# A change to a kernel

A Trainium2 kernel in raw Bass. Each change is traced through the code before it is run; then its result is given, and at the end why.

## The kernel

This version passes the check below. Parts that the changes do not touch are left out, as marked.

~~~python
import concourse.bass as bass
from concourse import mybir
from contextlib import ExitStack
F32 = mybir.dt.float32
F16 = mybir.dt.float16
# ... lines 6 to 11 stand in the diff
AX_X = mybir.AxisListType.X
P = 128
T = 1250
NT = 125
TILES = T // NT
CW = 418
CH = 3
TP = CW * CH
D = 768
FC = D // P
HALF = D // 2
EC = 160
EPS = 1e-5
NB0 = (2 * T // P + 8 + 1) // 2 * 2
NB1 = (2 * T // P + 16 + 1) // 2 * 2
BIG = -1.0e30
class Chain:
    def __init__(self, eng, sem, start=0):
        self.eng, self.sem, self.n = eng, sem, start
    def step(self, ins):
        self.n = self.n + 1
        return ins.then_inc(self.sem, 1)
    def wait(self):
        self.eng.wait_ge(self.sem, self.n)
    def then(self, ins):
        self.step(ins)
        self.wait()
class Kit:
    def __init__(self, nc, ctx):
        self.nc, self.ctx, self.sems, self.sem_ctx = nc, ctx, [], ctx
    def sb(self, name, shape, dt=F32, ctx=None):
        return (ctx or self.ctx).enter_context(self.nc.sbuf_tensor(name, shape, dt))
    def sem(self, name):
        handle = self.sem_ctx.enter_context(self.nc.semaphore(name))
        self.sems.append(handle)
        return handle
    def soft_sem(self, name):
        return self.ctx.enter_context(self.nc.semaphore(name))
    def clear_sems(self):
        with self.nc.Block(no_gpsimd_drain=True) as block:
            @block.gpsimd
            def _(pool):
                for handle in self.sems:
                    pool.sem_clear(handle)
        self.sems = []
# ... lines 57 to 60 left out
def ones_stage(k):
# ... lines 62 to 67 left out
    made, zeroed = k.sem("const_made"), k.sem("const_zeroed")
    with nc.Block(no_gpsimd_drain=True) as block:
# ... lines 70 to 79 left out
        def _(dve):
            nc.vector.memset(k.heads2[:], 0.0).then_inc(made, 1)
            nc.vector.memset(k.ones[:], 1.0).then_inc(made, 1)
            nc.vector.memset(k.avg[:], 1.0 / D).then_inc(made, 1)
            dve.wait_ge(made, 1)
            nc.vector.memset(k.heads2[0:64, 0:64], 1.0).then_inc(made, 1)
            nc.vector.memset(k.heads2[64:128, 64:128], 1.0).then_inc(made, 1)
def norm_nodes_stage(k, x_dram):
    nc, ps = k.nc, k.ps
# ... lines 89 to 91 left out
    with ExitStack() as ctx:
# ... lines 93 to 95 left out
        with nc.Block(no_gpsimd_drain=True) as block:
            @block.sync
            def _(sp):
                for g in range(2):
                    sp.dma_start(k.x_node[:, 5 * g:5 * g + 5, :],
                                 x_dram[625 * g:625 * g + 625, :].rearrange("(t p) d -> p t d", p=NT)).then_inc(loaded[g], 16)
# ... lines 102 to 131 left out
            def _(act):
                act.wait_ge(stats, 1)
                nc.scalar.activation(rstd[:], rstd[:], ACT.Sqrt).then_inc(rooted, 1)
                for c in range(FC):
                    g = 3 * (c % 2)
# ... lines 137 to 151 stand in the diff
                for j in range(4):
                    if j >= 2:
                        sp.wait_ge(kv_done, TILES * (j - 1))
                    sp.dma_start(wk[:, j % 2, :, :], w_kv[j]).then_inc(wl[j % 2], 16)
            @block.tensor
            def _(pe):
                for j in range(4):
                    pe.wait_ge(wl[j % 2], 16 * (j // 2 + 1))
                    for t in range(TILES):
# ... lines 161 to 163 left out
                        for c in range(FC):
                            mm = nc.tensor.matmul(ps[0:NT, n % 8, 0:HALF], k.nT[:, c, tile_cols(t)], wk[:, j % 2, c, :],
                                                  start=(c == 0), stop=(c == FC - 1))
# ... lines 167 to 172 stand in the diff
                    if n >= 2:
                        dve.wait_ge(kv_out, n - 1)
                    nc.vector.tensor_scalar(low[:, n % 2, :], ps[0:NT, n % 8, 0:HALF], 0.0, None, ALU.min).then_inc(kv_low, 1)
# ... lines 176 to 178 left out
                for n in range(2 * TILES, 4 * TILES):
                    j, t = n // TILES, n % TILES
                    dve.wait_ge(kv_done, n + 1)
# ... lines 182 to 190 stand in the diff
            def _(pe):
                for p in range(FC):
                    for t in range(TILES):
                        nc.tensor.matmul(ps[:, p, 0:P], kv[:, t, P * p:P * p + P], kv[:, t, D + P * p:D + P * p + P],
# ... lines 195 to 200 left out
            def _(dve):
                for p in range(FC):
                    dve.wait_ge(state, p + 1)
                    for h in range(2):
                        nc.vector.tensor_tensor(kvb[:, p, h * P:h * P + P], ps[:, p, h * P:h * P + P], k.heads2[:],
                                                ALU.mult).then_inc(masked, 1)
# ... lines 207 to 217 left out
                def _(sp):
                    for p in range(FC):
                        if p >= 2:
                            sp.wait_ge(q_done, p - 1)
                        sp.dma_start(wq[:, p % 2], w_q[p]).then_inc(q_in[p % 2], 16)
# ... lines 223 to 271 left out
                def _(act):
                    for p in range(FC):
                        act.wait_ge(q_low, p + 1)
                        nc.scalar.activation(qlow[:], qlow[:], ACT.Exp).then_inc(q_exp, 1)
def counts_stage(k, src_dram, dst_dram, dst_groups_dram):
    nc, ps = k.nc, k.ps
    U = 4
    NG = EC // U
# ... lines 280 to 286 left out
    with ExitStack() as ctx:
# ... lines 288 to 290 left out
        ge = k.sb("group_extrema", [NG, 2], F32, ctx=ctx)
# ... lines 292 to 301 left out
        st = k.sb("counts_rows", [NT, 2, TP], F32, ctx=ctx)
        far = k.sb("far_rows", [NT, TP], BF16, ctx=ctx)
        with nc.Block(no_gpsimd_drain=True) as block:
# ... lines 305 to 315 left out
            def _(pool):
                nc.gpsimd.memset(zero[:], 0.0).then_inc(row, 1)
                nc.gpsimd.iota(idx[:], [[1, TP]], base=0, channel_multiplier=0,
                               allow_small_or_imprecise_dtypes=True).then_inc(row, 1)
                pool.wait_ge(row, 2)
                nc.gpsimd.iota(gx[:], [[1, NG]], base=0, channel_multiplier=0,
                               allow_small_or_imprecise_dtypes=True).then_inc(row, 1)
            @block.vector
            def _(dve):
# ... lines 325 to 364 left out
                for g in range(PASSES):
                    first = dve.value_load(limi[0:1, 0, g:g + 1], min_val=0, max_val=NG - 1)
# ... lines 367 to 422 left out
            def _(act):
                for g in range(PASSES):
# ... lines 425 to 431 left out
                    for h in range(2):
                        t = 2 * g + h
                        for q in range(3):
# ... lines 435 to 437 left out
                            nc.scalar.activation(k.counts[:, 4 * q:4 * q + m, tile_cols(t)],
                                                 ps[0:NT, 6 + n % 2, 0:m * NT].rearrange("p (s n) -> p s n", s=m),
                                                 ACT.Copy).then_inc(placed, 1)
def aggregate_stage(k):
# ... lines 442 to 450 stand in the diff
                nc.scalar.activation(k.dinv[:], k.dinv[:], ACT.Sqrt).then_inc(rooted, 1)
# ... lines 452 to 457 stand in the diff
                dve.wait_ge(rooted, 1)
                nc.vector.reciprocal(k.dinv[:], k.dinv[:]).then_inc(inv, 1)
                dve.wait_ge(inv, 1)
                for t in range(TILES):
                    nc.vector.tensor_scalar(k.x_node[:, t, :], k.x_node[:, t, :], k.dinv[:, t:t + 1], None,
                                            ALU.mult).then_inc(scaled, 1)
# ... lines 464 to 490 left out
def project_stage(k, name, ins, w_dram, evacuate, extra_in=None):
    nc, ps = k.nc, k.ps
# ... lines 493 to 497 left out
        with nc.Block(no_gpsimd_drain=True) as block:
# ... lines 499 to 525 left out
            def _(dve):
                evacuate(dve, done, out)
def mix_project_stage(k, w_dram, bias_dram, x_dram):
    nc, ps = k.nc, k.ps
    x_in, b_in, badd = k.sem("x1_x"), k.sem("x1_bias"), k.sem("x1_bias_sum")
# ... lines 531 to 549 left out
def norm_stage(k, name):
    nc, ps = k.nc, k.ps
# ... lines 552 to 557 left out
        with nc.Block(no_gpsimd_drain=True) as block:
# ... lines 559 to 592 left out
def router_stage(k, name, E, rw_dram, rb_dram, renormalise, comb_dram, NB):
    nc, ps = k.nc, k.ps
    w_in, b_in, done, order, ex, turned, laid, stored = (k.sem(f"{name}_{x}") for x in (
        "w_in", "b_in", "scores", "order", "exp", "turned", "laid", "stored"))
    b0, cum, counted, consts = (k.sem(f"{name}_{x}") for x in ("neg", "one_hot", "counted", "consts"))
    with ExitStack() as ctx:
# ... lines 599 to 610 left out
        before = k.sb(f"{name}_before", [NT, NT], ctx=ctx)
        thr = k.sb(f"{name}_thr", [NT, TILES], ctx=ctx)
        bidx = k.sb(f"{name}_bidx", [NT, NB], ctx=ctx)
# ... lines 614 to 617 left out
        nblk = k.sb(f"{name}_nblk", [NT, E], ctx=ctx)
# ... lines 619 to 624 stand in the diff
                sp.dma_start(w[:], rw_dram).then_inc(w_in, 16)
                if rb_dram is not None:
                    sp.dma_start(rb[:], rb_dram.partition_broadcast(NT)).then_inc(b_in, 16)
# ... lines 628 to 669 left out
            def _(dve):
# ... lines 671 to 720 left out
                for e in range(E):
                    ch.then(nc.vector.tensor_tensor(start[:, e + 1:e + 2], start[:, e:e + 1], nblk[:, e:e + 1], ALU.add))
                ch.step(nc.vector.tensor_tensor(past[:], bidx[0:1, :].unsqueeze(2).broadcast_to([1, NB, E]),
                                                start[0:1, 1:E + 1].unsqueeze(1).broadcast_to([1, NB, E]), ALU.is_ge))
# ... lines 725 to 730 stand in the diff
                ch.wait()
                for j in range(2):
                    ch.step(nc.vector.tensor_reduce(row[:, j, :], hot[:, j], AX_X, ALU.add))
                ch.wait()
                ch.step(nc.vector.tensor_copy(k.slot[:], row[:]))
def scatter_stage(k, name, rows_dram):
    nc, ps = k.nc, k.ps
# ... lines 738 to 752 left out
            def _(act):
                for n in range(2 * TILES):
                    act.wait_ge(turned, n + 1)
                    nc.scalar.activation(node[:, n // 2, HALF * (n % 2):HALF * (n % 2) + HALF], ps[0:NT, n % 8, 0:HALF],
                                         ACT.Copy).then_inc(copied, 1)
# ... lines 758 to 765 left out
def combine_stage(k, name, rows_dram):
    nc, ps = k.nc, k.ps
    got = [k.soft_sem(f"{name}_got{h}") for h in range(4)]
    mixed, both, turned, added = (k.sem(f"{name}_{x}") for x in ("mixed", "both", "turned", "added"))
    with ExitStack() as ctx:
        y = k.sb(f"{name}_y", [NT, 4, 2, D], ctx=ctx)
        with nc.Block() as block:
# ... lines 773 to 798 left out
            def _(pe):
                for t in range(TILES):
                    pe.wait_ge(both, t + 1)
                    for h in range(2):
# ... lines 803 to 805 left out
                        for f in range(3):
# ... lines 807 to 816 stand in the diff
        "h_high", "h_split", "y_done", "y_out")}
    xl, wl, vl, st = ([k.sem(f"{name}_{n}{h}") for h in range(2)] for n in ("x_in", "w_in", "v_in", "stored"))
    with ExitStack() as ctx:
# ... lines 820 to 826 left out
        if gated:
            sg = k.sb(f"{name}_sg", [P, 256], ctx=ctx)
            hid = k.sb(f"{name}_hid", [P, 2, 256], ctx=ctx)
# ... lines 830 to 842 stand in the diff
        def count(j, h):
            return (j - h) * 8 + 16
        with nc.Block(no_gpsimd_drain=True) as block:
            @block.sync
# ... lines 847 to 859 stand in the diff
# ... lines 860 to 863 left out
                def turn_x(j, h):
                    pe.wait_ge(xl[h], count(j, h))
# ... lines 866 to 869 left out
                def product(j, h):
# ... lines 871 to 878 left out
# ... lines 879 to 884 stand in the diff
                                           (whi[:, h, c0:c0 + HALF], wlo[:, h, c0:c0 + HALF]), f, FC)
                        mm.then_inc(s["y_done"], 1)
                def turn_hidden(j, h):
                    pe.wait_ge(s["hidden"], j + 1)
                    ge(pe, s["h_split"], j)
                    for f in range(KH):
                        mm = nc.tensor.transpose(ps[:, 4, P * f:P * f + P], hid[:, h, P * f:P * f + P], k.ident[:])
                    mm.then_inc(s["h_turned"], 1)
                def result(j, h):
                    pe.wait_ge(s["h_split"], j + 1)
                    pe.wait_ge(s["v_split"], j + 1)
                    ge(pe, s["y_out"], j)
                    for f in range(KH):
                        for q in range(2):
                            c0 = W1 + D * f + HALF * q
                            mm = three(ps[:, 5 + q, 0:HALF], (hhi[:, f, :], hlo[:, f, :]),
# ... lines 901 to 917 stand in the diff
                    act.wait_ge(wl[h], count(j, h))
                    ge(act, s["h_done" if gated else "y_done"], j - 1)
                    nc.scalar.activation(whi[:, h, 0:W1], w[:, h, 0:W1], ACT.Copy).then_inc(s["w_high"], 1)
                def rest_high(j, h):
                    act.wait_ge(vl[h], count(j, h))
                    ge(act, s["y_done"], j - 1)
                    nc.scalar.activation(whi[:, h, W1:], w[:, h, W1:], ACT.Copy).then_inc(s["v_high"], 1)
                def x_high(j, h):
                    act.wait_ge(s["x_turned"], j + 1)
                    ge(act, s["h_done" if gated else "y_done"], j - 1)
                    nc.scalar.activation(xhi[:, h, :, :].rearrange("p (b f) n -> p b (f n)", b=2), ps[:, 0:2, 0:3 * P],
                                         ACT.Copy).then_inc(s["x_high"], 1)
                def y_out(j, h):
                    act.wait_ge(s["y_done"], j + 1)
                    ge(act, st[h], count(j, h) - 16)
                    b = 5 if gated else 2 + 2 * h
# ... lines 934 to 968 stand in the diff
                    dve.wait_ge(s["w_high"], j + 1)
                    nc.vector.tensor_tensor(wlo[:, h, 0:W1], w[:, h, 0:W1], whi[:, h, 0:W1].bitcast(F32), ALU.subtract)\
                        .then_inc(s["w_split"], 1)
                def rest_low(j, h):
                    dve.wait_ge(s["v_high"], j + 1)
                    nc.vector.tensor_tensor(wlo[:, h, W1:], w[:, h, W1:], whi[:, h, W1:].bitcast(F32), ALU.subtract)\
                        .then_inc(s["v_split"], 1)
                def x_low(j, h):
                    dve.wait_ge(s["x_high"], j + 1)
# ... lines 978 to 1004 stand in the diff
    with ExitStack() as ctx:
        eb = k.sb("rb_b", [E, D], ctx=ctx)
        ct = k.sb("rb_comb", [E, TP], ctx=ctx)
        with nc.Block(no_gpsimd_drain=True) as block:
            @block.sync
            def _(sp):
                sp.dma_start(eb[:], eb_dram).then_inc(eb_in, 16)
                sp.dma_start(ct[:], comb_dram[:, :]).then_inc(eb_in, 16)
# ... lines 1013 to 1022 left out
            def _(dve):
                for o in range(FC):
                    dve.wait_ge(done, o + 1)
                    g = 3 * (o % 2)
                    xo = k.xT[:, o, :].rearrange("p (c n) -> p c n", c=CH)
                    nc.vector.tensor_tensor(xo, xo, ps[:, g:g + CH, 0:CW], ALU.add).then_inc(out, 1)
def flow_attention_stage(k, w_qk, b_qk, w_v, b_v):
    nc, ps = k.nc, k.ps
# ... lines 1031 to 1037 left out
    with ExitStack() as ctx:
# ... lines 1039 to 1055 left out
        with nc.Block(no_gpsimd_drain=True) as block:
            @block.sync
            def _(sp):
                sp.dma_start(bqk[:], b_qk).then_inc(s["cols_in"], 16)
                for j in range(2 * FC):
                    if j >= 2:
                        sp.wait_ge(s["qk_done"], CH * (j - 1))
                    sp.dma_start(ws[:, j % 2], w_qk[j]).then_inc(wl[j % 2], 16)
# ... lines 1064 to 1089 left out
            def _(pe):
# ... lines 1091 to 1101 left out
                for j in range(2 * FC):
# ... lines 1103 to 1111 left out
                    if j >= 1:
# ... lines 1113 to 1125 stand in the diff
                    for side, src in ((0, qT), (1, kT)):
# ... lines 1127 to 1200 left out
            def _(dve):
# ... lines 1202 to 1217 left out
                nc.vector.reciprocal(fl[:, 1], fl[:, 3]).then_inc(s["flow1"], 1)
# ... lines 1219 to 1222 left out
                nc.vector.tensor_scalar(fl[:, 3], fl[:, 4], -1.0, 1.0, ALU.max, ALU.min).then_inc(s["flow2"], 1)
# ... lines 1224 to 1235 stand in the diff
                ch.then(nc.vector.tensor_tensor(fl[:, 4], fl[:, 3], tot[:, 1, :].unsqueeze(1).broadcast_to([NT, TILES, H]), ALU.mult))
                dve.wait_ge(s["v_out"], 2 * TILES)
                for t in range(TILES):
                    v3 = v_node[:, t, :].rearrange("p (h e) -> p h e", h=H)
                    nc.vector.tensor_tensor(v3, v3, fl[:, 4, t, :].unsqueeze(2).broadcast_to([NT, H, D // H]),
                                            ALU.mult).then_inc(s["vscaled"], 1)
# ... lines 1242 to 1251 left out
def flow_project_stage(k, w_dram, bias_dram):
    nc, ps = k.nc, k.ps
    wl = [k.sem(f"fp_weights{h}") for h in range(2)]
    done, gated, out, b_in, b2 = k.sem("fp_done"), k.sem("fp_gated"), k.sem("fp_out"), k.sem("fp_bias_in"), k.sem("fp_bias2")
# ... lines 1256 to 1259 left out
        with nc.Block(no_gpsimd_drain=True) as block:
            @block.sync
            def _(sp):
                sp.dma_start(bias[:], bias_dram).then_inc(b_in, 16)
                for o in range(FC):
                    if o >= 2:
                        sp.wait_ge(done, o - 1)
                    sp.dma_start(w[:, o % 2], w_dram[o]).then_inc(wl[o % 2], 16)
# ... lines 1268 to 1289 left out
            def _(dve):
                dve.wait_ge(b_in, 16)
                nc.vector.tensor_scalar(bias[:], bias[:], 2.0, None, ALU.mult).then_inc(b2, 1)
                for o in range(FC):
                    dve.wait_ge(gated, o + 1)
                    nc.vector.tensor_tensor(k.xT[:, o, :], k.xT[:, o, :], g_sb[:, o % 2, :], ALU.add).then_inc(out, 1)
def graph_layer(k, name, heads, F, w_dram, att_dram, b_dram, wide, h1_dram=None):
    nc, ps = k.nc, k.ps
    NF = F // P
    DEN = NF
    HB = 2 if wide else 1
    s = {n: k.sem(f"{name}_{n}") for n in (
        "h_done", "h_out", "al", "order", "as_diag", "as_row", "as_out", "far_read", "r_diag", "r_row", "r_out",
# ... lines 1303 to 1308 stand in the diff
        if wide:
# ... lines 1310 to 1314 left out
        al = k.sb(f"{name}_al", [NT, 2, 3, TILES], ctx=ctx)
# ... lines 1316 to 1330 stand in the diff
        with nc.Block(no_gpsimd_drain=True) as block:
            @block.sync
            def _(sp):
                def head_in(i):
                    if i >= 1:
                        sp.wait_ge(s["al"], 2 * TILES * i)
                    for j in range(2):
                        sp.dma_start(a_rows[:, j, :], att_dram[j, i].partition_broadcast(NT)).then_inc(at_in, 16)
                    if wide:
                        if i >= 1:
                            sp.wait_ge(s["h_done"], TILES * i)
# ... lines 1342 to 1347 stand in the diff
                    for t in range(TILES):
# ... lines 1349 to 1485 left out
            def _(dve):
# ... lines 1487 to 1527 left out
                def weights(i, c):
# ... lines 1529 to 1534 left out
                    for t in range(TILES + 2):
# ... lines 1536 to 1542 left out
                        if t >= 2:
                            m = n * TILES + t - 2
                            dve.wait_ge(s["exped"], m + 1)
                            nc.vector.tensor_tensor(pr[:, n % 2, t - 2, :], t1[:, m % 4, :], k.counts[:, t - 2, cols(c)],
                                                    ALU.mult).then_inc(s["p_made"], 1)
                            dve.wait_ge(s["p_made"], m + 1)
                def results(i, c):
                    n = CH * i + c
                    for f in range(NF):
                        m = NF * n + f
# ... lines 1553 to 1566 stand in the diff
                            dve.wait_ge(s["clipped"], 2 * m + 1)
                            nc.vector.tensor_scalar(o1[:, m % 2, :], o1[:, m % 2, :], b, 0.0, ALU.add, ALU.min).then_inc(s["clipped"], 1)
                            dve.wait_ge(s["elu_exp"], m + 1)
                            nc.vector.scalar_tensor_tensor(out=o2[:, m % 2, :], in0=o2[:, m % 2, :], scalar=-1.0, in1=o1[:, m % 2, :],
                                                           op0=ALU.add, op1=ALU.add).then_inc(s["result"], 1)
# ... lines 1572 to 1578 stand in the diff
                logits(0)
# ... lines 1580 to 1585 stand in the diff
                        logits(i + 1)
# ... lines 1587 to 1595 left out
    nc, ps = k.nc, k.ps
# ... lines 1597 to 1602 left out
        with nc.Block(no_gpsimd_drain=True) as block:
            @block.sync
            def _(sp):
                sp.dma_start(w[:], w_dram).then_inc(w_in, 16)
                for t in range(TILES):
                    if t >= 2:
                        sp.wait_ge(done, 2 * (t - 1))
                    sp.dma_start(h1[:, t % 2], h1_dram[:, :, tile_cols(t)].rearrange("c p n -> p c n")).then_inc(h_in[t % 2], 16)
# ... lines 1611 to 1624 left out
            def _(act):
                for n in range(2 * TILES):
                    act.wait_ge(done, n + 1)
                    nc.scalar.activation(k.h2[:, D * (n // 2) + HALF * (n % 2):D * (n // 2) + HALF * (n % 2) + HALF],
                                         ps[0:NT, n % 4, 0:HALF], ACT.Copy).then_inc(out, 1)
def shared_expert_stage(k, w13_dram, w2_dram, E):
    nc, ps = k.nc, k.ps
# ... lines 1632 to 1640 left out
        with nc.Block(no_gpsimd_drain=True) as block:
# ... lines 1642 to 1725 left out
    with k.nc.Block(no_gpsimd_drain=True) as block:
        @block.sync
        def _(sp):
            sp.dma_start(out_dram, src[:, :, 0:T]).then_inc(stored, 16)
            sp.wait_ge(stored, 16)
STOP = 99
def program(nc, a, out):
    with ExitStack() as ctx:
        k = Kit(nc, ctx)
        k.ps = ctx.enter_context(nc.psum_tensor("ps", [P, 8, 512], F32))
        k.sem_ctx = layer0 = ctx.enter_context(ExitStack())
        ones_stage(k)
# ... lines 1738 to 1753 stand in the diff
        out_f = out.rearrange("(c p) n -> p c n", p=P)
        def stop(n, src):
            if STOP == n:
# ... lines 1757 to 1813 stand in the diff
                    d = k.sb("dbg", [P, FC, TP], ctx=dbg)
                    move_stage(k, "dbg_in", d[:], h1_dram[0:FC].rearrange("c p n -> p c n"))
                    store_stage(k, d, out_f)
                return
            k.clear_sems()
# ... lines 1819 to 1852 stand in the diff
        @block.sync
        def _(sp):
            sp.dma_start(dst, src).then_inc(moved, 16)
            sp.wait_ge(moved, 16)
def kernel(**inputs):
# ... lines 1858 to 1873 left out
    def pairs(w1, w3):
# ... lines 1875 to 1907 left out
~~~

## The check

Each version is built for the chip and then run in the instruction-level simulator with its race detector on. The run must end, and the outputs must be finite and agree with the reference within bounds. A version can fail by a data race, a semaphore race, a deadlock, NaN or inf, wrong values, a read of memory that it has not written, or a refusal by the build. The simulator fills memory that was never written with NaN and refuses most reads of bytes that still belong to an earlier tile.

## Change 1, to the kernel above

~~~diff
--- before.py
+++ after.py
@@ -6,6 +6,7 @@
 F32R = mybir.dt.float32r
 BF16 = mybir.dt.bfloat16
 I32 = mybir.dt.int32
+I16 = mybir.dt.int16
 U32 = mybir.dt.uint32
 ACT = mybir.ActivationFunctionType
 ALU = mybir.AluOpType
@@ -137,15 +138,18 @@
                     act.wait_ge(turned, c + 1)
                     nc.scalar.activation(k.nT[:, c, 0:8 * NT].rearrange("p (b n) -> p b n", b=2), ps[:, g:g + 2, 0:4 * NT], ACT.Copy)
                     nc.scalar.activation(k.nT[:, c, 8 * NT:T], ps[:, g + 2, 0:2 * NT], ACT.Copy).then_inc(copied, 1)
-def linear_attention_stage(k, w_kv, w_q):
+def linear_attention_stage(k, w_kv, w_q, rows_dram):
     nc, ps = k.nc, k.ps
     wl = [k.sem(f"la_weights{h}") for h in range(2)]
+    cleared, zeroed = k.sem("rows_cleared"), k.sem("la_zeroed")
+    pairs = rows_dram.rearrange("(b p) n -> p b n", p=P)
     kv_done, kv_low, kv_exp, kv_out = k.sem("la_kv_done"), k.sem("la_kv_low"), k.sem("la_kv_exp"), k.sem("la_kv_out")
     with ExitStack() as ctx:
         kv = k.sb("la_kv", [NT, TILES, 2 * D], ctx=ctx)
         kvb = k.sb("la_kvb", [P, FC, 2 * P], ctx=ctx)
         wk = k.sb("la_w", [P, 2, FC, HALF], ctx=ctx)
         low = k.sb("la_low", [NT, 2, HALF], ctx=ctx)
+        zeros = k.attT[:].rearrange("p f n -> p (f n)")[:, 0:2 * D].rearrange("p (b n) -> p b n", b=2)
         with nc.Block(no_gpsimd_drain=True) as block:
             @block.sync
             def _(sp):
@@ -167,6 +171,7 @@
                         mm.then_inc(kv_done, 1)
             @block.vector
             def _(dve):
+                nc.vector.memset(zeros, 0.0).then_inc(zeroed, 1)
                 for n in range(2 * TILES):
                     j, t = n // TILES, n % TILES
                     dve.wait_ge(kv_done, n + 1)
@@ -182,9 +187,13 @@
                     nc.vector.tensor_copy(kv[:, t, HALF * j:HALF * j + HALF], ps[0:NT, n % 8, 0:HALF]).then_inc(kv_out, 1)
             @block.scalar
             def _(act):
+                act.wait_ge(zeroed, 1)
                 for n in range(2 * TILES):
                     act.wait_ge(kv_low, n + 1)
                     nc.scalar.activation(low[:, n % 2, :], low[:, n % 2, :], ACT.Exp).then_inc(kv_exp, 1)
+                    if n < NB1 // 2:
+                        act.dma_start(pairs[:, 2 * n:2 * n + 2, :], zeros).then_inc(cleared, 16)
+                act.wait_ge(cleared, 16 * (NB1 // 2))
         state, masked = k.sem("la_state"), k.sem("la_masked")
         with nc.Block(no_gpsimd_drain=True) as block:
             @block.tensor
@@ -442,9 +451,11 @@
     nc, ps = k.nc, k.ps
     rooted, inv, scaled, dg = k.sem("deg_root"), k.sem("deg_inverse"), k.sem("agg_scaled"), k.sem("agg_diag")
     rowd, rows_out, done, out = k.sem("agg_row"), k.sem("agg_row_out"), k.sem("agg_done"), k.sem("agg_out")
+    cast, kept = k.sem("counts_cast"), k.sem("counts_kept")
     with ExitStack() as ctx:
         dg_sb = k.sb("agg_diag", [NT, TILES, NT], ctx=ctx)
         dinvb = k.sb("dinv_rows", [P, TP], ctx=ctx)
+        whole = k.sb("counts_int", [NT, TILES, TP], I16, ctx=ctx)
         with nc.Block(no_gpsimd_drain=True) as block:
             @block.scalar
             def _(act):
@@ -452,6 +463,13 @@
                 act.wait_ge(rowd, 1)
                 nc.scalar.activation(dinvb[:, 0:1000].rearrange("p (b n) -> p b n", b=2), ps[:, 6:8, 0:500], ACT.Copy)
                 nc.scalar.activation(dinvb[:, 1000:T], ps[:, 5, 0:250], ACT.Copy).then_inc(rows_out, 1)
+                for t in range(TILES):
+                    nc.scalar.activation(whole[:, t, :], k.counts[:, t, :], ACT.Copy).then_inc(cast, 1)
+            @block.sync
+            def _(sp):
+                sp.wait_ge(cast, TILES)
+                sp.dma_start(k.counts_dram[:, :, :], whole[:]).then_inc(kept, 16)
+                sp.wait_ge(kept, 16)
             @block.vector
             def _(dve):
                 nc.vector.memset(dinvb[:, T:TP], 0.0)
@@ -619,6 +637,8 @@
         row = k.sb(f"{name}_row", [NT, 2, TILES], ctx=ctx)
         past = k.sb(f"{name}_past", [1, NB, E], ctx=ctx)
         bex = k.sb(f"{name}_bex", [1, NB], ctx=ctx)
+        half = k.sb(f"{name}_half", [1, NB // 2], ctx=ctx)
+        pairs = k.sb(f"{name}_pairs", [1, 1], ctx=ctx)
         with nc.Block(no_gpsimd_drain=True) as block:
             @block.sync
             def _(sp):
@@ -725,6 +745,9 @@
                 ch.then(nc.vector.tensor_scalar(nblk[:], start[:, 0:E], float(P), None, ALU.mult))
                 ch.step(nc.vector.tensor_reduce(bex[:], past[:], AX_X, ALU.add))
                 ch.then(nc.vector.tensor_tensor(pos[:], pos[:], nblk[:].unsqueeze(1).broadcast_to([NT, TILES, E]), ALU.add))
+                ch.then(nc.vector.tensor_scalar(half[:], bidx[0:1, 0:NB:2], start[0:1, E:E + 1], None, ALU.is_lt))
+                ch.then(nc.vector.tensor_reduce(pairs[:], half[:], AX_X, ALU.add))
+                ch.step(nc.vector.tensor_scalar(k.more_pairs[:], pairs[:], -3.0, 0.0, ALU.add, ALU.max))
                 ch.step(nc.vector.tensor_scalar(k.block_expert[:, 0:NB], bex[:], float(E - 1), None, ALU.min))
                 for j in range(2):
                     ch.step(nc.vector.tensor_tensor(hot[:, j], hot[:, j], pos[:], ALU.mult))
@@ -807,10 +830,10 @@
                             mm = nc.tensor.transpose(ps[:, n % 8, NT * f:NT * f + NT], y[:, t % 4, 0, P * (3 * h + f):P * (3 * h + f) + P],
                                                      k.ident[0:NT, 0:NT])
                         mm.then_inc(turned, 1)
-def block_stage(k, name, NB, E, w_dram, x_rows, y_rows, gated):
+def block_stage(k, name, NB, E, w_dram, rows_dram, gated):
     nc, ps = k.nc, k.ps
     WC = FC * D
-    W1 = FC * 512 if gated else WC
+    W1 = FC * 512 if gated else WC // 2
     KH = 2
     s = {n: k.sem(f"{name}_{n}") for n in (
         "x_turned", "x_high", "x_split", "w_high", "w_split", "v_high", "v_split", "h_done", "sig", "u1", "hidden", "h_turned",
@@ -830,13 +853,17 @@
             hhi = k.sb(f"{name}_hh", [P, KH, P], F32R, ctx=ctx)
             hlo = k.sb(f"{name}_hl", [P, KH, P], F32R, ctx=ctx)
         def run(eng, step):
+            more = eng.value_load(k.more_pairs[0:1, 0:1], min_val=0, max_val=NB // 2 - 3)
             for j in range(4):
                 step(j, j % 2, False)
-            with eng.Fori(2, NB // 2 - 1) as i:
+            with eng.Fori(2, more + 2) as i:
                 for h in range(2):
                     step(2 * i + h, h, False)
             for h in range(2):
-                step(NB - 2 + h, h, h == 1)
+                step(2 * more + 4 + h, h, h == 1)
+            return 2 * more + 5
+        def first(j):
+            return isinstance(j, int) and j == 0
         def ge(eng, sem, value):
             if not isinstance(value, int) or value > 0:
                 eng.wait_ge(sem, value)
@@ -847,13 +874,12 @@
             def _(sp):
                 def step(j, h, last):
                     ge(sp, s["x_turned"], j - 1)
-                    sp.dma_start(x[:, h, :], x_rows[bass.ds(j * P, P), :]).then_inc(xl[h], 16)
+                    sp.dma_start(x[:, h, :], rows_dram[bass.ds(j * P, P), :]).then_inc(xl[h], 16)
                     e = sp.value_load(k.block_expert[0:1, bass.ds(j, 1)], min_val=0, max_val=E - 1)
                     ge(sp, s["w_split"], j - 1)
                     sp.dma_start(w[:, h, 0:W1], w_dram[bass.ds(e, 1), :, 0:W1].rearrange("e p n -> (e p) n")).then_inc(wl[h], 16)
-                    if gated:
-                        ge(sp, s["v_split"], j - 1)
-                        sp.dma_start(w[:, h, W1:], w_dram[bass.ds(e, 1), :, W1:].rearrange("e p n -> (e p) n")).then_inc(vl[h], 16)
+                    ge(sp, s["v_split"], j - 1)
+                    sp.dma_start(w[:, h, W1:], w_dram[bass.ds(e, 1), :, W1:].rearrange("e p n -> (e p) n")).then_inc(vl[h], 16)
                 run(sp, step)
             @block.tensor
             def _(pe):
@@ -879,6 +905,8 @@
                     else:
                         ge(pe, s["y_out"], j - 1)
                         for f in range(FC):
+                            if D * f == W1:
+                                pe.wait_ge(s["v_split"], j + 1)
                             for q in range(2):
                                 c0 = D * f + HALF * q
                                 mm = three(ps[:, 2 + 2 * h + q, 0:HALF], (xhi[:, h, f, :], xlo[:, h, f, :]),
@@ -901,17 +929,18 @@
                                        (whi[:, h, c0:c0 + HALF], wlo[:, h, c0:c0 + HALF]), f, KH)
                     mm.then_inc(s["y_done"], 1)
                 def step(j, h, last):
-                    product(j, h)
-                    if gated and not (isinstance(j, int) and j == 0):
-                        result(j - 1, 1 - h)
+                    if gated and not first(j):
+                        turn_hidden(j - 1, 1 - h)
                     if not last:
                         turn_x(j + 1, 1 - h)
-                    if gated:
-                        turn_hidden(j, h)
+                    product(j, h)
+                    if gated and not first(j):
+                        result(j - 1, 1 - h)
                 turn_x(0, 0)
-                run(pe, step)
+                j = run(pe, step)
                 if gated:
-                    result(NB - 1, 1)
+                    turn_hidden(j, 1)
+                    result(j, 1)
             @block.scalar
             def _(act):
                 def weights_high(j, h):
@@ -934,35 +963,39 @@
                     nc.scalar.activation(y[:, h, :].rearrange("p (b n) -> p b n", b=2), ps[:, b:b + 2, 0:HALF],
                                          ACT.Copy).then_inc(s["y_out"], 1)
                     act.wait_ge(s["y_out"], j + 1)
-                    act.dma_start(y_rows[bass.ds(j * P, P), :], y[:, h, :]).then_inc(st[h], 16)
+                    act.dma_start(rows_dram[bass.ds(j * P, P), :], y[:, h, :]).then_inc(st[h], 16)
+                def hidden_high(j):
+                    act.wait_ge(s["h_turned"], j + 1)
+                    ge(act, s["y_done"], j)
+                    nc.scalar.activation(hhi[:].rearrange("p f n -> p (f n)"), ps[:, 4, 0:256], ACT.Copy).then_inc(s["h_high"], 1)
                 def step(j, h, last):
+                    if gated and not first(j):
+                        hidden_high(j - 1)
                     if not last:
+                        x_high(j + 1, 1 - h)
                         weights_high(j + 1, 1 - h)
                     if gated:
+                        rest_high(j, h)
                         act.wait_ge(s["h_done"], j + 1)
                         ge(act, s["u1"], j)
                         nc.scalar.activation(sg[:], ps[:, 2 + h, 0:256], ACT.Sigmoid).then_inc(s["sig"], 1)
-                        if not (isinstance(j, int) and j == 0):
+                        if not first(j):
                             y_out(j - 1, 1 - h)
-                    if not last:
-                        x_high(j + 1, 1 - h)
-                        if gated:
+                    else:
+                        if not last:
                             rest_high(j + 1, 1 - h)
-                    if gated:
-                        act.wait_ge(s["h_turned"], j + 1)
-                        ge(act, s["y_done"], j)
-                        nc.scalar.activation(hhi[:].rearrange("p f n -> p (f n)"), ps[:, 4, 0:256], ACT.Copy).then_inc(s["h_high"], 1)
-                    else:
                         y_out(j, h)
+                x_high(0, 0)
                 weights_high(0, 0)
-                x_high(0, 0)
+                if not gated:
+                    rest_high(0, 0)
+                j = run(act, step)
                 if gated:
-                    rest_high(0, 0)
-                run(act, step)
-                if gated:
-                    y_out(NB - 1, 1)
+                    hidden_high(j)
+                    y_out(j, 1)
                 for h in range(2):
-                    act.wait_ge(st[h], 16 * (NB // 2))
+                    act.wait_ge(st[h], 8 * (j + 1))
+                    nc.scalar.activation(y[:, h, 0:1], y[:, h, 0:1], ACT.Copy)
             @block.vector
             def _(dve):
                 def weights_low(j, h):
@@ -978,27 +1011,31 @@
                     nc.vector.tensor_tensor(xlo[:, h, :, :].rearrange("p (b f) n -> p b (f n)", b=2), ps[:, 0:2, 0:3 * P],
                                             xhi[:, h, :, :].rearrange("p (b f) n -> p b (f n)", b=2).bitcast(F32),
                                             ALU.subtract).then_inc(s["x_split"], 1)
+                def hidden_low(j):
+                    dve.wait_ge(s["h_high"], j + 1)
+                    nc.vector.tensor_tensor(hlo[:].rearrange("p f n -> p (f n)"), ps[:, 4, 0:256],
+                                            hhi[:].rearrange("p f n -> p (f n)").bitcast(F32), ALU.subtract).then_inc(s["h_split"], 1)
                 def step(j, h, last):
+                    if gated and not first(j):
+                        hidden_low(j - 1)
                     if not last:
+                        x_low(j + 1, 1 - h)
                         weights_low(j + 1, 1 - h)
                     if gated:
+                        rest_low(j, h)
                         dve.wait_ge(s["sig"], j + 1)
                         nc.vector.tensor_tensor(hid[:, h, :], ps[:, 2 + h, 0:256], sg[:], ALU.mult).then_inc(s["u1"], 1)
                         dve.wait_ge(s["u1"], j + 1)
                         nc.vector.tensor_tensor(hid[:, h, :], ps[:, 2 + h, 256:512], hid[:, h, :], ALU.mult).then_inc(s["hidden"], 1)
-                    if not last:
-                        x_low(j + 1, 1 - h)
-                        if gated:
-                            rest_low(j + 1, 1 - h)
-                    if gated:
-                        dve.wait_ge(s["h_high"], j + 1)
-                        nc.vector.tensor_tensor(hlo[:].rearrange("p f n -> p (f n)"), ps[:, 4, 0:256],
-                                                hhi[:].rearrange("p f n -> p (f n)").bitcast(F32), ALU.subtract).then_inc(s["h_split"], 1)
+                    elif not last:
+                        rest_low(j + 1, 1 - h)
+                x_low(0, 0)
                 weights_low(0, 0)
-                x_low(0, 0)
+                if not gated:
+                    rest_low(0, 0)
+                j = run(dve, step)
                 if gated:
-                    rest_low(0, 0)
-                run(dve, step)
+                    hidden_low(j)
 def routed_bias_stage(k, eb_dram, comb_dram, E):
     nc, ps = k.nc, k.ps
     done, eb_in, out = k.sem("rb_done"), k.sem("rb_in"), k.sem("rb_out")
@@ -1113,13 +1150,15 @@
                         turn(j - 1)
                 turn(2 * FC - 1)
         b_in, v_in = k.sem("fa_vbias_in"), [k.sem(f"fa_v_in{h}") for h in range(2)]
-        bv = k.sb("fa_bv", [NT, D], ctx=ctx)
+        bv = k.sb("fa_bv", [NT, HALF], ctx=ctx)
         with nc.Block(no_gpsimd_drain=True) as block:
             @block.sync
             def _(sp):
-                sp.dma_start(bv[:], b_v.partition_broadcast(NT)).then_inc(b_in, 16)
+                sp.dma_start(bv[:], b_v[0:HALF].partition_broadcast(NT)).then_inc(b_in, 16)
                 for h in range(2):
                     sp.dma_start(w[:, h], w_v[h]).then_inc(v_in[h], 16)
+                sp.wait_ge(s["v_out"], TILES)
+                sp.dma_start(bv[:], b_v[HALF:D].partition_broadcast(NT)).then_inc(b_in, 16)
             @block.tensor
             def _(pe):
                 def dots(step, done):
@@ -1224,12 +1263,13 @@
                 dve.wait_ge(s["exp"], 2)
                 nc.vector.tensor_reduce(tot[:, 0, :], fl[:, 3].rearrange("p t h -> p h t"), AX_X, ALU.add).then_inc(s["exp"], 1)
                 ch.step(nc.vector.tensor_tensor(fl[:, 2], fl[:, 2], fl[:, 0], ALU.mult))
-                dve.wait_ge(b_in, 16)
                 for n in range(2 * TILES):
                     h, t = n // TILES, n % TILES
+                    if t == 0:
+                        dve.wait_ge(b_in, 16 * (h + 1))
                     dve.wait_ge(s["v_done"], n + 1)
                     nc.vector.tensor_tensor(v_node[:, t, HALF * h:HALF * h + HALF], ps[0:NT, 5 + n % 3, 0:HALF],
-                                            bv[:, HALF * h:HALF * h + HALF], ALU.add).then_inc(s["v_out"], 1)
+                                            bv[:], ALU.add).then_inc(s["v_out"], 1)
                 dve.wait_ge(s["total"], 1)
                 ch.then(nc.vector.reciprocal(tot[:, 1, :], ps[0:NT, 3, 0:H]))
                 ch.then(nc.vector.tensor_scalar(tot[:, 1, :], tot[:, 1, :], float(T), None, ALU.mult))
@@ -1303,6 +1343,7 @@
         "low", "exped", "p_made", "summed", "agg", "inverse", "scaled", "clipped", "elu_exp", "result")}
     w_in, at_in, b_in = k.sem(f"{name}_w_in"), k.sem(f"{name}_att_in"), k.sem(f"{name}_b_in")
     far_in = [k.sem(f"{name}_far_in{h}") for h in range(2)]
+    c_in = k.sem(f"{name}_counts_in")
     st_out = [k.sem(f"{name}_stored{h}") for h in range(2)] if wide else None
     LR = 0.2
     with ExitStack() as ctx:
@@ -1316,15 +1357,16 @@
         mx = k.sb(f"{name}_mx", [NT, 5, TILES], ctx=ctx)
         rows = k.sb(f"{name}_rows", [P, 2, TP], ctx=ctx)
         far = k.sb(f"{name}_far", [NT, 2, T], BF16, ctx=ctx)
-        tt = k.sb(f"{name}_scratch", [NT, 6 * CW], ctx=ctx)
+        scratch = k.sb(f"{name}_scratch", [P, 6 * CW], ctx=ctx)
+        o1 = scratch[:, 0:2 * CW].rearrange("p (s n) -> p s n", s=2)
+        rden = scratch[:, 2 * CW:3 * CW]
+        tt = scratch[0:NT, :]
         t1, t2 = (tt[:, a * CW:b * CW].rearrange("p (s n) -> p s n", n=CW) for a, b in ((0, 4), (4, 6)))
         dg = tt[:, 0:T].rearrange("p (t n) -> p t n", n=NT)
         scr = tt[:, T:T + F]
         mscr = tt[:, T:T + T // 2].bitcast(BF16)
         pr = k.sb(f"{name}_p", [NT, 2, TILES, CW], ctx=ctx)
         sm = k.sb(f"{name}_sm", [NT, 2, CW], ctx=ctx)
-        rden = k.sb(f"{name}_rden", [P, CW], ctx=ctx)
-        o1 = k.sb(f"{name}_o1", [P, 2, CW], ctx=ctx)
         o2 = k.sb(f"{name}_o2", [P, 2, CW], ctx=ctx)
         bias = k.sb(f"{name}_bias", [P, heads * NF], ctx=ctx)
         NR = TILES * heads
@@ -1342,6 +1384,8 @@
                         sp.dma_start(w[:], w_dram[i]).then_inc(w_in, 16)
                 sp.dma_start(bias[:], b_dram).then_inc(b_in, 16)
                 head_in(0)
+                if wide:
+                    sp.dma_start(k.counts[:], k.counts_dram[:, :, :]).then_inc(c_in, 16)
                 for i in range(heads):
                     if i + 1 < heads:
                         head_in(i + 1)
@@ -1553,14 +1597,14 @@
                         base = (NF + 1) * n
                         if f == 0:
                             dve.wait_ge(s["agg"], base + 2)
-                            ch.then(nc.vector.tensor_scalar(rden[:], ps[:, DEN, 0:CW], 1e-16, None, ALU.add))
-                            nc.vector.reciprocal(rden[:], rden[:]).then_inc(s["inverse"], 1)
+                            ch.then(nc.vector.tensor_scalar(rden, ps[:, DEN, 0:CW], 1e-16, None, ALU.add))
+                            nc.vector.reciprocal(rden, rden).then_inc(s["inverse"], 1)
                             dve.wait_ge(s["inverse"], n + 1)
                         dve.wait_ge(s["agg"], base + (1 if f == 0 else f + 2))
                         if wide:
                             if m >= 2:
                                 dve.wait_ge(st_out[m % 2], 16 * (m // 2))
-                            nc.vector.tensor_tensor(o1[:, m % 2, :], ps[:, f, 0:CW], rden[:], ALU.mult).then_inc(s["scaled"], 1)
+                            nc.vector.tensor_tensor(o1[:, m % 2, :], ps[:, f, 0:CW], rden, ALU.mult).then_inc(s["scaled"], 1)
                             dve.wait_ge(s["scaled"], m + 1)
                             b = bias[:, NF * i + f:NF * i + f + 1]
                             nc.vector.tensor_scalar(o2[:, m % 2, :], o1[:, m % 2, :], b, 0.0, ALU.add, ALU.max).then_inc(s["clipped"], 1)
@@ -1572,7 +1616,7 @@
                         else:
                             if m >= 2:
                                 dve.wait_ge(s["result"], m - 1)
-                            nc.vector.tensor_tensor(o1[:, m % 2, :], ps[:, f, 0:CW], rden[:], ALU.mult).then_inc(s["scaled"], 1)
+                            nc.vector.tensor_tensor(o1[:, m % 2, :], ps[:, f, 0:CW], rden, ALU.mult).then_inc(s["scaled"], 1)
                             dve.wait_ge(s["scaled"], m + 1)
                             nc.vector.scalar_tensor_tensor(out=k.xT[:, f, cols(c)], in0=o1[:, m % 2, :], scalar=bias[:, f:f + 1],
                                                            in1=k.xT[:, f, cols(c)], op0=ALU.add, op1=ALU.add).then_inc(s["result"], 1)
@@ -1580,6 +1624,8 @@
                 as_diag(0)
                 maxima(0)
                 dve.wait_ge(b_in, 16)
+                if wide:
+                    dve.wait_ge(c_in, 16)
                 for i in range(heads):
                     weights(i, 0)
                     if i + 1 < heads:
@@ -1738,16 +1784,17 @@
         nbuf = k.sb("normed", [P, TILES * D])
         k.nT = nbuf[:, 0:FC * TP].rearrange("p (c n) -> p c n", c=FC)
         k.h2 = nbuf[0:NT, :]
+        xbuf = k.sb("x", [P, TILES * D])
+        k.xT = xbuf[:, 0:FC * TP].rearrange("p (c n) -> p c n", c=FC)
+        k.x_node = xbuf[0:NT, :].rearrange("p (t d) -> p t d", t=TILES)
         k.dinv = k.sb("dinv", [NT, TILES])
         k.slot = k.sb("slot", [NT, 2, TILES], U32)
         k.weight = k.sb("choice_weight", [NT, TILES, 2])
         k.block_expert = k.sb("block_expert", [1, NB1], I32)
-        x_rows = nc.dram_tensor("x_rows", (NB1 * P, D), F32, kind="Internal").ap()
-        y_rows0 = nc.dram_tensor("y_rows0", (NB0 * P, D), F32, kind="Internal").ap()
-        y_rows1 = nc.dram_tensor("y_rows1", (NB1 * P, D), F32, kind="Internal").ap()
+        k.more_pairs = k.sb("more_pairs", [1, 1], I32)
+        rows = nc.dram_tensor("expert_rows", (NB1 * P, D), F32, kind="Internal").ap()
         k.far_dram = nc.dram_tensor("far", (TILES, NT, T), BF16, kind="Internal").ap()
-        k.counts_dram = nc.dram_tensor("counts_keep", (NT, TILES, TP), F32, kind="Internal").ap()
-        x_park = nc.dram_tensor("x_park", (P, FC, TP), F32, kind="Internal").ap()
+        k.counts_dram = nc.dram_tensor("counts_keep", (NT, TILES, TP), I16, kind="Internal").ap()
         comb0 = nc.dram_tensor("comb0", (8, TP), F32, kind="Internal").ap()
         comb1 = nc.dram_tensor("comb1", (16, TP), F32, kind="Internal").ap()
         h1_dram = nc.dram_tensor("h1", (16, P, TP), F32, kind="Internal").ap()
@@ -1757,57 +1804,47 @@
                 store_stage(k, src, out_f)
             return STOP == n
         with ExitStack() as first:
-            k.x_node = k.sb("x_node", [NT, TILES, D], ctx=first)
             k.attT = k.sb("attT", [P, FC, TP], ctx=first)
-            clear_rows_stage(k, x_rows)
             norm_nodes_stage(k, a["x"])
             if stop(1, k.nT):
                 return
-            linear_attention_stage(k, a["L0_kv"], a["L0_q"])
+            linear_attention_stage(k, a["L0_kv"], a["L0_q"], rows)
             if stop(2, k.attT):
                 return
             k.counts = k.sb("counts", [NT, TILES, TP], ctx=first)
             counts_stage(k, a["src"], a["dst"], a["dst_groups"])
-            move_stage(k, "counts_kept", k.counts_dram[:, :, :], k.counts[:])
             aggregate_stage(k)
             if stop(3, k.nT):
                 return
-            k.xT = k.sb("x_first", [P, FC, TP], ctx=first)
             mix_project_stage(k, a["L0_out"], a["L0_bias"], a["xT"])
-            move_stage(k, "x1_parked", x_park, k.xT[:])
-        with ExitStack() as mid:
-            k.xT = k.sb("x_mid", [P, FC, TP], ctx=mid)
-            move_stage(k, "x1_back", k.xT[:], x_park)
-            if stop(4, k.xT):
+        if stop(4, k.xT):
+            return
+        norm_stage(k, "ln1")
+        if stop(5, k.nT):
+            return
+        router_stage(k, "r0", 8, a["L0_router_w"], a["L0_router_b"], True, comb0, NB0)
+        scatter_stage(k, "s0", rows)
+        block_stage(k, "e0", NB0, 8, a["L0_experts"], rows, False)
+        combine_stage(k, "c0", rows)
+        routed_bias_stage(k, a["L0_expert_b"], comb0, 8)
+        if stop(6, k.xT):
+            return
+        k.clear_sems()
+        layer0.close()
+        k.sem_ctx = layer1 = ctx.enter_context(ExitStack())
+        norm_stage(k, "ln2")
+        if stop(7, k.nT):
+            return
+        with ExitStack() as att:
+            k.attT = k.sb("attT1", [P, FC, TP], ctx=att)
+            flow_attention_stage(k, a["L1_qk"], a["L1_b_qk"], a["L1_v"], a["L1_b_v"])
+            if stop(8, k.attT):
                 return
-            norm_stage(k, "ln1")
-            if stop(5, k.nT):
-                return
-            router_stage(k, "r0", 8, a["L0_router_w"], a["L0_router_b"], True, comb0, NB0)
-            scatter_stage(k, "s0", x_rows)
-            block_stage(k, "e0", NB0, 8, a["L0_experts"], x_rows, y_rows0, False)
-            combine_stage(k, "c0", y_rows0)
-            routed_bias_stage(k, a["L0_expert_b"], comb0, 8)
-            if stop(6, k.xT):
-                return
-            k.clear_sems()
-            layer0.close()
-            k.sem_ctx = layer1 = ctx.enter_context(ExitStack())
-            norm_stage(k, "ln2")
-            if stop(7, k.nT):
-                return
-            with ExitStack() as att:
-                k.attT = k.sb("attT1", [P, FC, TP], ctx=att)
-                flow_attention_stage(k, a["L1_qk"], a["L1_b_qk"], a["L1_v"], a["L1_b_v"])
-                if stop(8, k.attT):
-                    return
-                flow_project_stage(k, a["L1_proj"], a["L1_b_proj"])
-            if stop(9, k.xT):
-                return
-            move_stage(k, "x2_parked", x_park, k.xT[:])
+            flow_project_stage(k, a["L1_proj"], a["L1_b_proj"])
+        if stop(9, k.xT):
+            return
         with ExitStack() as graph:
-            k.counts = k.sb("counts1", [NT, TILES, TP], ctx=graph)
-            move_stage(k, "counts_back", k.counts[:], k.counts_dram[:, :, :])
+            k.counts = k.sb("counts1", [NT, TILES, TP], I16, ctx=graph)
             graph_layer(k, "g1", 4, 512, a["L1_W1"], a["L1_att1"], a["L1_b1"], True, h1_dram)
             if STOP == 10:
                 with ExitStack() as dbg:
@@ -1819,34 +1856,16 @@
             layer1.close()
             k.sem_ctx = ctx.enter_context(ExitStack())
             project_wide_stage(k, a["L1_W2"], h1_dram)
-            k.xT = k.sb("x_graph", [P, FC, TP], ctx=graph)
-            move_stage(k, "x2_back", k.xT[:], x_park)
             graph_layer(k, "g2", 1, D, None, a["L1_att2"], a["L1_b2"], False)
-            move_stage(k, "x3_parked", x_park, k.xT[:])
-        k.xT = k.sb("x_last", [P, FC, TP])
-        move_stage(k, "x3_back", k.xT[:], x_park)
         if stop(11, k.xT):
             return
         norm_stage(k, "ln3")
         router_stage(k, "r1", 16, a["L1_gate_w"], None, False, comb1, NB1)
         shared_expert_stage(k, a["L1_sw13"], a["L1_sw2"], 2)
-        scatter_stage(k, "s1", x_rows)
-        block_stage(k, "e1", NB1, 16, a["L1_experts"], x_rows, y_rows1, True)
-        combine_stage(k, "c1", y_rows1)
+        scatter_stage(k, "s1", rows)
+        block_stage(k, "e1", NB1, 16, a["L1_experts"], rows, True)
+        combine_stage(k, "c1", rows)
         store_stage(k, k.xT, out_f)
-def clear_rows_stage(k, rows_dram):
-    nc = k.nc
-    cleared, zeroed = k.sem("rows_clear"), k.sem("rows_zeroed")
-    with nc.Block(no_gpsimd_drain=True) as block:
-        @block.vector
-        def _(dve):
-            nc.vector.memset(k.attT[:, 0, 0:D], 0.0).then_inc(zeroed, 1)
-        @block.sync
-        def _(sp):
-            sp.wait_ge(zeroed, 1)
-            for b in range(NB1):
-                sp.dma_start(rows_dram[b * P:(b + 1) * P, :], k.attT[:, 0, 0:D]).then_inc(cleared, 16)
-            sp.wait_ge(cleared, 16 * NB1)
 def move_stage(k, name, dst, src):
     moved = k.sem(name)
     with k.nc.Block(no_gpsimd_drain=True) as block:
~~~

### Trace

1. Inventory, in diff order.
- `I16` alias.
- linear_attention: zeroing of `rows_dram` from a view of `k.attT`, on the ACT queue; semaphores `rows_cleared`, `la_zeroed`.
- aggregate: `whole` I16, ACT casts, SP store; semaphores `cast`, `kept`.
- router: `half`, `pairs`, `k.more_pairs`.
- block: one `rows_dram` for input and output; W1 halved when ungated; runtime trip count; reordered PE, ACT and DVE steps.
- flow attention: `bv` halved and loaded twice.
- graph: `o1` and `rden` moved into `scratch`; counts loaded under `c_in`.
- program: `xbuf` holds both `x_node` and `xT`; parks and moves removed.

2. Zeroing. NB1 = (19+16+1)//2*2 = 36, so 18 DMAs cover block pairs 0-1 up to 34-35, and the loop has 20 trips. `act.wait_ge(zeroed, 1)` precedes the first. Does anything rewrite `attT` before the DMAs land? `act.wait_ge(cleared, 16 * (NB1 // 2))` asks for 288, the full total, inside the same block. The view takes 1536 of 7524 columns on all 128 partitions. Closed.

3. Aggregate. ACT reads F32 counts and writes int16 in SBUF, which is legal. SP waits `cast` >= 10, stores int16 to int16 with no cast, then waits 16. The old copy was taken before this stage; whether an unseen line edits `k.counts` here is not shown, and the printed lines scale `x_node` instead. Space: 25,080 bytes are added, but the old `x_first` (30,096) was not yet live and `xbuf` stands in for `x_node`; the following mix stage formerly held more.

4. `xbuf`. `x_node` and `xT` overlap. `x_node` is scaled in aggregate; mix_project then fills `xT` in a later block. `nT` is separate (`nbuf`). The old park copied every `xT` byte after mix_project, so the pad columns were written there. Leaving `xT` in place through the graph gives g2's `in1=k.xT` its data without `x2_back`. Is the SBUF name "x" also an input's name? The input declarations are left out, so that stays unknown.

5. Router. `half` marks even block numbers below `start[E]`; the sum is ceil(blocks/2). 2500 choices need at least 20 blocks, so pairs >= 10 and more >= 7. `ch.then` orders half, pairs and more_pairs; the later `ch.wait()` covers the last. F32 to I32 is exact for these values. The steps are j = 0..3, then i from 2 to more+1, then 2·more+4 and 2·more+5: 2·more+6 = 2·pairs steps. The maximum, NB//2-3, gives NB. The returned j is 2·more+5, and `8 * (j + 1)` = 16·(more+3), exactly the stores per slot.

6. Rows in place. Can the y store of block j overtake the x load of block j? The store follows `y_done`, which follows the product of j, which needs turn_x(j) and its `xl[h]` wait. Other loads touch other rows. On the second use, padding rows hold finite layer-0 data. Rows past the last processed pair are not destinations of any choice. Closed.

7. Gated order, step j. PE: turn_hidden(j-1), turn_x(j+1), product(j), result(j-1). ACT: hidden_high(j-1), x_high(j+1), weights_high(j+1), rest_high(j), sigmoid(j), y_out(j-1). DVE: hidden_low(j-1), x_low(j+1), weights_low(j+1), rest_low(j), hidden(j).
At j=0, PE turns x1, then product 0 uses x_low(0) and weights_low(0), both issued before the loop. At j=1, turn_hidden(0) needs `hidden` 1, from DVE step 0; result(0) needs `h_split` 1 from DVE step 1 and `v_split` 1 from DVE step 0. In a middle trip x_high(j+1) needs `h_done` >= j, from product(j-1), which PE has already issued. SP's v load for j needs `v_split` >= j-1, from DVE step j-2. At the end PE, ACT and DVE each run the tail for hidden j. No cycle.
Buffers: `hhi` is rewritten at hidden_high(j-1) after `y_done` >= j-1, that is result(j-2). `hid[h]` is rewritten at j+1 after hidden_low(j-1), which follows turn_hidden(j-1). Banks 0-1 and 4 pass PE, ACT, DVE through the high and split semaphores.

8. Ungated: W1 = 2304, and D·3 = 2304, so PE waits `v_split` at f=3. rest_high(j+1) and rest_low(j+1) run in step j, with rest 0 before the loop. rest_high(j) waits `y_done` >= j-1, which frees `whi` of j-2. The closing one-column copies follow the `st[h]` waits.

9. `bv`. SP reloads after `v_out` >= 10, when all h=0 adds are done; DVE waits `b_in` >= 32 at h=1. The first 16 landed before any `v_out`, so no mixed increments arise.

10. Graph overlay. `o1` is scratch columns 0:836 = t1 slots 0 and 1; `rden` is 836:1254 = t1 slot 2, and touches `scr` at 1250:1254. Each weights call ends with DVE waiting the last `p_made`, so t1 is dead before results writes it. Conversely, results ends with a DVE read of `o1`; the next weights call reuses slots from (10n)%4, 0 or 2. `rden`'s last read is waited for through `scaled`. The last `o1[1]` read raises `result`, with no printed wait on it before t1 slot 1 is rewritten. The overlapping writer seems to be DVE, whose queue the Trainium skill calls strict FIFO, but its engine and waits are in lines left out. If ACT wrote t1 first, or a same-engine write after read counts, this is a race; the passing code does guard such cases (`dve.wait_ge(s["clipped"], 2 * m + 1)`). It stays open.

11. Counts load. One DMA, `dve.wait_ge(c_in, 16)` before weights. int16 times F32 is a legal DVE operand mix. g1's space trades F32 counts (50,160) for int16 (25,080) plus `xbuf` (30,720), less `rden` and `o1` (5,016): about +624 bytes. Unseen tiles prevent a full total.

12. Weighing. The rewritten block pipeline, the trip count and the shared rows close on printed lines. The riskiest new access is `o1` in t1's columns: the `p_made` wait closes one direction, while the other rests on DVE order and unseen lines. Next are the name "x" and the tight graph space. A pass is the likelier forecast, with a data race the first alternative.

Verdict before the run: it passes the check (chance of passing: 64 in 100).

### Result

The version failed with a data race.

~~~text
RaceCondition: Single-core race (core 0)
WRITE(g1_scratch) without proper synchronization with prior op READ(g1_scratch) which is DVE instruction #1323, but this WRITE is only synchronized with DVE instructions through #1322.
Prior Instruction I-9419 : DVE TensorScalarPtr wait:S[g1_elu_exp]>=12 out=[dt.float32@g1_o2_set+418:[[836, 128], [1, 418]]] in=[dt.float32@g1_o2_set+418:[[836, 128], [1, 418]], -1, dt.float32@g1_scratch_set+418:[[2508, 128], [1, 418]]] op0=AluOpType.add reverse0=False op1=AluOpType.add reverse1=False apply_transpose=False is_tensor_scalar_addr=False is_scalar_tensor_tensor=True is_tensor_tensor_scan=False negate_second_output=False  update:S[g1_result]++1
Current Instruction I-9424 : DVE TensorScalarPtr out=[dt.float32@g1_scratch_set+375:[[2508, 125], [1, 125]]] in=[dt.float32@ident_set:[[128, 125], [1, 125]], dt.float32@g1_al_set+33:[[60, 125], [1, 1]]] op0=AluOpType.mult reverse0=False op1=AluOpType.bypass reverse1=False apply_transpose=False is_tensor_scalar_addr=False is_scalar_tensor_tensor=False is_tensor_tensor_scan=False negate_second_output=False  update:S[g1_as_diag]++1
~~~

## Trying a fix

Step 10 found it: the prior op is the last `o1[1]` read (m = 11, raising `g1_result` to 12). The rewriter is `as_diag(1)` through `dg`, columns 375:500 against 418:836, rather than `t1`. DVE must wait for `result` when `results` ends, which covers every later scratch user.

~~~diff
--- before.py
+++ after.py
@@ -1621,4 +1621,5 @@
                             nc.vector.scalar_tensor_tensor(out=k.xT[:, f, cols(c)], in0=o1[:, m % 2, :], scalar=bias[:, f:f + 1],
                                                            in1=k.xT[:, f, cols(c)], op0=ALU.add, op1=ALU.add).then_inc(s["result"], 1)
+                    dve.wait_ge(s["result"], NF * (n + 1))
                 logits(0)
                 as_diag(0)
~~~

Both branches raise `result` once per m, so NF * (n + 1) is exactly the count when `results` ends: 12 for the reported case. Only earlier DVE work is awaited, so no cycle arises, and no space or semaphore is added. The run had already passed the name "x" and the first head's overlay. What remains is a fault hidden later, in the second graph layer or the gated blocks, whose closing lines are only partly printed. Chance of passing: 77 in 100.

The patched version passed the check.

The run confirms that a DVE wait on `result` at the end of `results` closes the reported pair; the patched version was not run on a chip. It cures the fault and keeps the overlay, giving up only whatever overlap a DVE instruction had with the last `o1` read of each chunk. That `as_diag(1)` is the writer's call is likely, since its body is left out. The wait in g2 was not tested alone. That the wait covers every later user of `scratch`, as the try says, rests on lines that are left out; the passing run only bears it out.

## Why change 1 failed

For this check, a DVE write over bytes that an earlier DVE instruction reads needs a wait or an explicit drain that covers that read: the message reports a pair that had neither. Before the change `o1` was its own tensor, so no `dg` write could meet it.

Harm on a chip is unclear. The Trainium skill's page "PSUM — Partial Sum Buffer" calls the DVE queue strict FIFO, and the hazard measured on "VectorE: DVE Perf Modes" is read-after-write. Whether a chip would spoil these bytes was not measured here.

The trace in hindsight. Step 10 found the right read and missed the right writer. It compared `o1` only with `t1`, apart from `scr` for `rden`. The printed alias `dg = tt[:, 0:T]` spans columns 0 to 1249 and covers both `o1` slots; it was never listed.

The step then left the suspicion open by asking whether "a same-engine write after read counts", and step 12 forecast a pass. The passing code's `dve.wait_ge(s["clipped"], 2 * m + 1)`, quoted in that step, shows DVE waiting on DVE. It guards a write after read: the first `tensor_scalar` reads `o1`, and the one behind the wait rewrites `o1` in place. So the step was right that "the passing code does guard such cases".

Running m = 11 in the wide branch would have shown `result` reaching 12 with no wait after it at the end of `results`. Following every alias of `scratch` would have led to `dg`. The same step was right that `rden`'s last read is covered through `scaled`.

To carry over. When a buffer is moved into a shared scratch tensor, list every alias of those columns and, for each last read, find a wait or an explicit drain before the next alias's write. Do this even when both instructions are on DVE, because this check counts a same-engine write after read as a race.
